# A change to a kernel

A Trainium2 kernel in raw Bass. Each change is traced through the code before it is run; then its result is given, and at the end why.

## The inputs

The reference program's inputs, by name, type and shape:

~~~text
x: float32 [64, 32, 256]
ctx_1024: float32 [64, 257, 128]
mask_BxS2_bf1: bool [64, 257]
L0_xattn_Wq: float32 [256, 2048]
L0_xattn_Wk: float32 [128, 1024]
L0_xattn_Wv: float32 [128, 1024]
L0_xattn_Wo: float32 [2048, 256]
L0_attn_Wqkv_w: float32 [768, 256]
L0_attn_Wqkv_b: float32 [768]
L0_attn_out_w: float32 [256, 256]
L0_attn_out_b: float32 [256]
L0_ffn_router_w: float32 [64, 256]
L0_ffn_w_gate: float32 [64, 256, 96]
L0_ffn_w_up: float32 [64, 256, 96]
L0_ffn_w_down: float32 [64, 96, 256]
L1_xattn_Wq: float32 [256, 2048]
L1_xattn_Wk: float32 [128, 2048]
L1_xattn_Wv: float32 [128, 2048]
L1_xattn_Wo: float32 [2048, 256]
L1_xattn_gq: float32 [128]
L1_xattn_gk: float32 [128]
L1_attn_wq_codes: float32 [256, 2048]
L1_attn_wq_scales: float32 [8, 2048]
L1_attn_bq: float32 [2048]
L1_attn_wk_codes: float32 [256, 2048]
L1_attn_wk_scales: float32 [8, 2048]
L1_attn_bk: float32 [2048]
L1_attn_wv_codes: float32 [256, 2048]
L1_attn_wv_scales: float32 [8, 2048]
L1_attn_bv: float32 [2048]
L1_attn_wo_codes: float32 [2048, 256]
L1_attn_wo_scales: float32 [64, 256]
L1_attn_bo: float32 [256]
L1_ffn_gate_w: float32 [256, 8]
L1_ffn_fc1_w: float32 [8, 256, 256]
L1_ffn_fc1_b: float32 [8, 256]
L1_ffn_fc2_w: float32 [8, 256, 256]
L1_ffn_fc2_b: float32 [8, 256]
L1_ffn_alpha: float32 [8]
~~~

## The kernel

This version passes the check below. Parts that the changes do not touch are left out, as marked.

~~~python
from contextlib import ExitStack
import concourse.bass as bass
from concourse import mybir
ALU = mybir.AluOpType
ACT = mybir.ActivationFunctionType
F32 = mybir.dt.float32
U32 = mybir.dt.uint32
AX_X = mybir.AxisListType.X
P = 128
B, T, D = 64, 32, 256
S2, DC = 257, 128
H, HD = 16, 128
# ... lines 13 to 17 left out
TOP = 2
NC = D // P
NT = B * T // P
BT = P // T
# ... lines 22 to 31 left out
DENSE = 2
RT = NT - DENSE
ROOM = RT * P
TILES = TOP * RT + E1 - 1
# ... lines 36 to 42 stand in the diff
    def __call__(self, ins, alone=False):
        self.n += 1
        ins.then_inc(self.sem, 1)
        self.eng.wait_ge(self.sem, self.base + self.n)
        if alone:
            apart(self.eng, self.passed)
def apart(eng, passed):
    eng.sem_inc(passed, 1)
# ... lines 51 to 53 left out
    def sb(self, name, shape, dt=F32):
        return self.ctx.enter_context(self.nc.sbuf_tensor(f"{self.name}_{name}", shape, dt))
    def ps(self, name, shape=(P, 512), dt=F32):
        return self.ctx.enter_context(self.nc.psum_tensor(f"{self.name}_{name}_ps", list(shape), dt))
    def sem(self, name):
        handle = self.ctx.enter_context(self.nc.semaphore(f"{self.name}_{name}"))
        self.sems.append(handle)
        return handle
# ... lines 62 to 71 left out
def begin(nc, I, x_sb, ident, folded):
    with ExitStack() as ctx:
        sc = Scope(nc, ctx, "in")
# ... lines 75 to 85 left out
        def _(sp):
# ... lines 87 to 92 left out
            sp.dma_start(x_sb[:, 0:NT, :], I["x"].rearrange("(n b) t d -> (b t) n d", b=BT)).then_inc(x_loaded, 16)
# ... lines 94 to 145 left out
class KeyNorms:
# ... lines 147 to 149 left out
    def __init__(self, sc, ident, ctxT, wk, stats, sums, rk_dram, chunks, banks=NQ, spans=(), groups=()):
        self.ident, self.ctxT, self.wk, self.stats, self.sums, self.rk_dram = ident, ctxT, wk, stats, sums, rk_dram
# ... lines 152 to 166 left out
    def rows(c):
# ... lines 168 to 170 left out
    def keys(self, pe, c):
        n = self.rows(c)
# ... lines 173 to 178 left out
    def turn(self, pe, j):
# ... lines 180 to 183 left out
        for c in range(a, b):
            n = self.rows(c)
            ins = pe.transpose(self.rk_ps[0:H, (c - a) * P:(c - a) * P + n], self.sums[0:n, c, :], self.ident[0:n, 0:n])
        ins.then_inc(self.rk_turned, 1)
    def square(self, act, c):
        n = self.rows(c)
# ... lines 190 to 196 left out
    def root(self, act, k, from_act=True):
        a, b = self.spans[k]
        n = self.rows(b - 1)
# ... lines 200 to 211 left out
    def stat(self, dve, c, q):
        n, m = self.rows(c), self.order[c] * self.NQ + q
# ... lines 214 to 221 left out
    def add_up(self, dve, k, first=None, from_dve=True):
        a, b = self.spans[k]
        first = self.first if first is None else first
        n = self.rows(b - 1)
# ... lines 226 to 233 left out
        to = self.sums[0:n, a:b, :].rearrange("p c (h q e) -> p c q e h", q=2, e=2)
# ... lines 235 to 238 left out
    def invert(self, dve, j, roots):
        a, b = self.groups[j]
        n = self.rows(b - 1)
# ... lines 242 to 263 left out
def cross_attention(nc, I, layer, x_sb, ident, ctxT, folded, spare, rk_dram, last_cols, pairs, slots_all=None,
                    weights_all=None, slot_out=None, after=None, head=None, slot_rows=None, held=None):
    with ExitStack() as ctx:
        sc = Scope(nc, ctx, f"xa{layer}")
# ... lines 268 to 275 left out
        RING, SCALES = (8, 4) if layer else (4, 2)
        ROWS = 8
# ... lines 278 to 280 left out
        KB = S2 // P
# ... lines 282 to 304 left out
        if layer == 0:
# ... lines 306 to 310 left out
            rows, last_rows = held[:, :].rearrange("p (n k d) -> p n k d", n=ROWS, k=KB), sc.sb("last_rows", [B, DC])
# ... lines 312 to 329 left out
        last_ready, rows_loaded, ones_set = sc.sem("last_ready"), sc.sem("rows_loaded"), sc.sem("ones_set")
        passed, act_passed, pool_passed = sc.sem("passed"), sc.sem("act_passed"), sc.sem("pool_passed")
# ... lines 332 to 343 left out
        scored, exped = sc.sem("scored"), sc.sem("exped")
# ... lines 345 to 351 left out
        def _(sp):
            if layer == 0:
                sp.dma_start(mask_rows[:, :], I["mask_BxS2_bf1"]).then_inc(rows_loaded, 16)
# ... lines 355 to 361 left out
                def store(item, b):
                    sp.wait_ge(ctx_kept, item + 1)
                    to = pairs[bass.ds(item, 1), :, :].rearrange("a p n -> p (a n)")
                    sp.dma_start(to[:, 0:S2], ctxT[:, bass.ds(item * S2, S2)]).then_inc(columns_stored, 16)
# ... lines 366 to 371 left out
                def clear(n):
                    sp.dma_start(parts[bass.ds(n, 1), :, :].rearrange("a p d -> p (a d)"), zeros).then_inc(cleared, 16)
# ... lines 374 to 426 left out
        def _(pe):
# ... lines 428 to 443 left out
            def turn_ctx(i, b):
                at, half = b % ROWS, b % 2
                pe.wait_ge(keys_loaded[at], (i * (NB // ROWS) + b // ROWS) * 32 + 32)
# ... lines 447 to 463 left out
            def score(i, s):
# ... lines 465 to 471 left out
                pe.matmul(score_ps[s % 2][:, 0:S2], qT[:, b, r * HR:(r + 1) * HR, :].rearrange("p h t -> p (h t)"),
                          columns[:, b % RING, :] if layer else ctxT[:, bass.ds((i * NB + b) * S2, S2)], start=True, stop=True).then_inc(scored, 1)
# ... lines 474 to 492 left out
            def project(i, t, heads):
                if heads.start == 0:
                    pe.wait_ge(mix_kept, i * NB + (t + 1) * BT)
# ... lines 496 to 650 left out
        def _(dve):
# ... lines 652 to 661 left out
            def normalize(g):
                dve.wait_ge(rstd_ready, g + 1)
                dve.wait_ge(x_turned, g)
                for t in range(G):
                    dve.tensor_scalar(xn[:, t, :], x_sb[:, bass.ds(g * G + t, 1), :], mv[:, t, 0:1], rstd[:, t:t + 1],
                                      ALU.subtract, ALU.mult).then_inc(normed, 1)
# ... lines 668 to 675 left out
            def weigh(i, s):
# ... lines 677 to 689 left out
                dve.wait_ge(scored, i * ST + s + 1)
# ... lines 691 to 712 left out
            def add(i, t):
                dve.wait_ge(projected, i * G + t + 1)
                tile = x_sb[:, bass.ds(i * G + t, 1), :].rearrange("p a d -> p (a d)")
                dve.tensor_tensor(tile, tile, misc_ps[t][:, 0:D], ALU.add).then_inc(added, 1)
# ... lines 717 to 771 left out
            if layer == 0:
                dve.wait_ge(rows_loaded, 16)
# ... lines 774 to 801 left out
        def _(pool):
# ... lines 803 to 862 left out
            def next_places(g):
# ... lines 864 to 867 left out
                pool.tensor_copy(places[:, :, :], slots_all[:, bass.ds(g * G, G), :]).then_inc(placed, 1)
                pool.wait_ge(placed, g)
                apart(pool, pool_passed)
            def gather(rows):
                for n in rows:
                    t, k = n // K0, n % K0
                    pool.indirect_dma_start(out=got[:, t, k, :], out_offset=None, in_=slot_out,
                                            in_offset=bass.IndirectOffsetOnAxis(ap=places[:, t, k:k + 1], axis=0),
# ... lines 876 to 917 left out
def self_attention(nc, I, x_sb, ident, folded, wk_next, router):
    with ExitStack() as ctx:
        sc = Scope(nc, ctx, "sa0")
# ... lines 921 to 938 left out
        passed, dve_chain, pool_chain = sc.sem("passed"), sc.sem("dve_chain"), sc.sem("pool_chain")
# ... lines 940 to 942 left out
        v_made, v_kept, scored, based = sc.sem("v_made"), sc.sem("v_kept"), sc.sem("scored"), sc.sem("based")
# ... lines 944 to 952 left out
        def tile_of(n):
            return x_sb[:, bass.ds(n, 1), :].rearrange("p a d -> p (a d)")
# ... lines 955 to 971 left out
        def _(pe):
# ... lines 973 to 991 left out
            def score(n, odd):
# ... lines 993 to 996 left out
                for c in range(NC):
                    for b in range(BT):
                        q = slice(b * T, (b + 1) * T)
                        pe.matmul(score_ps[odd][q, c * HC:(c + 1) * HC, :], qkT[:, odd, c, q],
                                  k_heads[:, odd, c * HC:(c + 1) * HC, q], start=True, stop=True).then_inc(scored, 1)
# ... lines 1002 to 1062 left out
        def _(act):
# ... lines 1064 to 1071 left out
            def keep_v(n, odd):
                if not isinstance(n, int) or n > 1:
                    act.wait_ge(mixed, BT * (n - 1))
# ... lines 1075 to 1112 left out
        def _(dve):
            LINKS = 4
            FIRST = 7
            def stats_of(n, link):
                row_stats(dve, tile_of(n), stats, mv, link).then_inc(var_ready, 1)
            def normalize(n):
                dve.wait_ge(rstd_ready, n + 1)
                dve.wait_ge(x_turned, n)
                dve.tensor_scalar(xn[:, :], tile_of(n), mv[:, 0:1], rstd[:, 0:1], ALU.subtract, ALU.mult).then_inc(normed, 1)
            def shift(n, odd, link):
                dve.wait_ge(scored, NC * BT * (n + 1))
# ... lines 1124 to 1126 left out
                dve.tensor_tensor(blocks[:, odd, :, :], score_ps[odd][:, :, :], per_head(top[:, :]), ALU.subtract).then_inc(shifted, 1)
            def flip(n, odd, link):
                if not isinstance(n, int) or n > 1:
                    dve.wait_ge(mixed, BT * (n - 1))
# ... lines 1131 to 1135 left out
            def divide(n, odd):
                dve.wait_ge(mix_turned, n)
                dve.wait_ge(mixed, BT * (n + 1))
# ... lines 1139 to 1141 left out
            def add(n):
                dve.wait_ge(based, n + 1)
                dve.wait_ge(projected, n + 1)
                dve.tensor_tensor(tile_of(n), tile_of(n), out_ps[:, 0:D], ALU.add).then_inc(added, 1)
# ... lines 1146 to 1173 left out
        def _(pool):
# ... lines 1175 to 1189 left out
            def add_bias(n):
                pool.wait_ge(normed, n + 1)
                apart(pool, passed)
                pool.tensor_tensor(tile_of(n), tile_of(n), bias_out[:, :], ALU.add).then_inc(based, 1)
            def mask_keys(n, odd):
                for c in range(NC):
                    if not isinstance(n, int) or n > 1:
                        pool.wait_ge(scored, NC * BT * (n - 1))
# ... lines 1198 to 1215 left out
def route(nc, I, x_sb, ident, router, slots_all, weights_all, slot_rows, norms_of, w_in, w_out, next_loads):
    with ExitStack() as ctx:
        sc = Scope(nc, ctx, "rt")
        RING = 4
# ... lines 1220 to 1223 left out
        prob, rest, chosen, before = (sc.sb(n, [P, E0]) for n in ("prob", "rest", "chosen", "before"))
# ... lines 1225 to 1233 left out
        passed, dve_chain, pool_chain = sc.sem("passed"), sc.sem("dve_chain"), sc.sem("pool_chain")
# ... lines 1235 to 1239 left out
        scattered = [sc.pool_dma_sem(f"scattered{p}") for p in range(RING)]
# ... lines 1241 to 1313 left out
        def _(dve):
# ... lines 1315 to 1320 left out
            def normalize(n):
                dve.wait_ge(rstd_ready, n + 1)
                if n >= RING:
                    dve.wait_ge(scattered[n % RING], n // RING * (16 * K0))
                dve.tensor_scalar(xn[:, n % RING, :], x_sb[:, n, :], mv[:, n % 2, 0:1], rstd[:, n % 2:n % 2 + 1],
                                  ALU.subtract, ALU.mult).then_inc(normed, 1)
# ... lines 1327 to 1340 left out
            def place(n):
# ... lines 1342 to 1348 left out
                if n > 1:
                    dve.wait_ge(scattered[(n - 2) % RING], ((n - 2) // RING + 1) * (16 * K0))
# ... lines 1351 to 1391 left out
        def _(pool):
# ... lines 1393 to 1401 left out
            def scale_of(n):
# ... lines 1403 to 1406 left out
                at = slice(n % 2, n % 2 + 1)
                link(pool.tensor_scalar(rstd[:, at], mv[:, n % 2, 1:2], LN_EPS, None, ALU.add))
                pool.tensor_tensor(rstd[:, at], rstd[:, at], minus_half[:, :], ALU.pow).then_inc(rstd_ready, 1)
            def scatter(n):
                pool.wait_ge(places_ready, n + 1)
                apart(pool, passed)
                for k in range(K0):
                    pool.indirect_dma_start(out=slot_rows, out_offset=bass.IndirectOffsetOnAxis(ap=places[:, n % 2, k:k + 1], axis=0),
                                            in_=xn[:, n % RING, :], in_offset=None, bounds_check=SLOTS - 1, oob_is_err=False
                                            ).then_inc(scattered[n % RING], 16)
# ... lines 1417 to 1424 left out
            for u in range(RING):
                pool.wait_ge(scattered[u], NT // RING * (16 * K0))
# ... lines 1427 to 1429 left out
LATE_CHUNKS = 2
EXPERT_CHUNKS = E0 // 2 // 4 * sum(TURN_CHUNKS) + LATE_CHUNKS
ROOTED = 100
BRIDGE = ROUTE_CHUNKS + EXPERT_CHUNKS
# ... lines 1434 to 1443 left out
def experts(nc, I, ident, slot_rows, slot_out, norms_of, w_in, w_out, part_in):
    with ExitStack() as ctx:
        sc = Scope(nc, ctx, "ex")
        BUF = EXPERT_RING
# ... lines 1448 to 1450 left out
        rows = sc.sb("rows", [P, BUF, D])
# ... lines 1452 to 1462 left out
        rows_loaded, loaded = [sc.sem(f"rows_loaded{n}") for n in range(BUF)], [sc.sem(f"loaded{n}") for n in range(BUF)]
# ... lines 1464 to 1467 left out
        out_made, out_kept, passed = sc.sem("out_made"), sc.sem("out_kept"), sc.sem("passed")
# ... lines 1469 to 1472 left out
        late = range(BRIDGE - LATE_CHUNKS, BRIDGE)
# ... lines 1474 to 1480 left out
        def _(sp):
            loads = expert_loads(sp, I, w_in, w_out)
            def load_rows(t):
                sp.dma_start(rows[:, t % BUF, :], slot_rows[t * P:(t + 1) * P, :]).then_inc(rows_loaded[t % BUF], 16)
# ... lines 1485 to 1491 left out
        def _(pe):
            def turn(t):
                pe.wait_ge(rows_loaded[t % BUF], t // BUF * 16 + 16)
# ... lines 1495 to 1626 left out
def first_rows(sc, xn=None):
# ... lines 1628 to 1630 left out
def bridge(nc, I, x_sb, ident, ctxT, slots_all, weights_all, slot_out, wk, wv, wo, gains, norms_of, folded, wq, head):
    with ExitStack() as ctx:
        sc = Scope(nc, ctx, "br")
# ... lines 1634 to 1645 left out
        passed, added = sc.sem("passed"), [sc.sem(f"added{u}") for u in range(G)]
# ... lines 1647 to 1656 left out
        assert EARLY + 3 == len(groups) and [c for h in CHUNKS for c in CHUNKS[h]] == list(range(BRIDGE, ALL_CHUNKS))
# ... lines 1658 to 1663 left out
        def _(pe):
            def turn_head(h):
                at, ps = slice(h * HD, (h + 1) * HD), turned_ps[h % 2]
                if h > 1:
                    pe.wait_ge(wT_ready, h - 1)
                for c in range(NC):
                    pe.transpose(ps[:, c * P:(c + 1) * P], wq[:, c, at], ident[:, :])
                pe.transpose(ps[:, 2 * P:3 * P], wk[:, at], ident[:, :])
                pe.transpose(ps[:, 3 * P:4 * P], wv[:, at], ident[:, :]).then_inc(turned, 1)
# ... lines 1673 to 1707 left out
        def _(dve):
# ... lines 1709 to 1719 left out
            def add(k, t):
                if k == 0:
                    dve.wait_ge(gathered[t], 16 * K0)
                else:
                    dve.wait_ge(added[t], k)
                dve.scalar_tensor_tensor(out=x_sb[:, t, :], in0=got[:, t, k, :], scalar=weights_all[:, t * K0 + k:t * K0 + k + 1],
                                         in1=x_sb[:, t, :], op0=ALU.mult, op1=ALU.add).then_inc(added[t], 1)
# ... lines 1727 to 1748 left out
            for t in range(G):
                dve.wait_ge(var_ready, t + 1)
                dve.tensor_scalar(head["xn"][:, t, :], x_sb[:, t, :], head["mv"][:, t, 0:1], head["rstd"][:, t:t + 1],
                                  ALU.subtract, ALU.mult).then_inc(normed, 1)
            assert FIRST_ADD + SPREAD < H
        @block.gpsimd
        def _(pool):
            for t in range(G + 1):
                to = got[:, t] if t < G else next_rows(ctxT)[:, 0]
                apart(pool, passed)
                for k in range(K0):
                    pool.indirect_dma_start(out=to[:, k, :], out_offset=None, in_=slot_out,
                                            in_offset=bass.IndirectOffsetOnAxis(ap=slots_all[:, t, k:k + 1], axis=0),
# ... lines 1762 to 1771 left out
        sc = Scope(nc, ctx, "moe")
# ... lines 1773 to 1796 left out
class fp4_weights:
    def __init__(self, I, big, spare):
        self.I = I
# ... lines 1800 to 1818 left out
    def load_scales(self, sp, m, loaded):
        PARTS = P // FP4_ROWS
        name, g = self.pieces[m]
        chunks, cols = self.place(name, g)
        rows = self.I[f"L1_attn_{name}_scales"].rearrange("(c b) n -> b c n", b=PARTS)
        for b in range(PARTS):
            sp.dma_start(self.scale_slot(m)[b * FP4_ROWS:(b + 1) * FP4_ROWS, :, :],
                         rows[b][chunks, cols].partition_broadcast(FP4_ROWS)).then_inc(loaded, 16)
def self_attention_fp4(nc, I, x_sb, ident, weights, ahead, w, q, expert_rows, expert_ids):
    with ExitStack() as ctx:
        sc = Scope(nc, ctx, "sa1")
        G = 4
        NG = H // G
        S = 2
        NP = NT // S
# ... lines 1834 to 1851 left out
        passed, dve_chain, pool_chain = sc.sem("passed"), sc.sem("dve_chain"), sc.sem("pool_chain")
        var_ready, rstd_ready, normed = sc.sem("var_ready"), sc.sem("rstd_ready"), sc.sem("normed")
        x_turned, xnT_ready = sc.sem("x_turned"), sc.sem("xnT_ready")
        q_made, q_kept, k_made, k_kept, v_made, v_kept = (sc.sem(n) for n in (
            "q_made", "q_kept", "k_made", "k_kept", "v_made", "v_kept"))
# ... lines 1857 to 1863 stand in the diff
        best, pair, codes = (sc.sb("r_" + n, [P, S, E1]) for n in ("best", "pair", "codes"))
        before, picked = sc.sb("r_before", [P, E1]), sc.sb("r_picked", [P, S * TOP, E1])
        low, r_sum = sc.sb("r_low", [P, S]), sc.sb("r_sum", [P, 4, S])
        places = sc.sb("r_places", [P, S, TOP], U32)
        number, numbers, no_one = sc.sb("number", [P, S, TOP]), sc.sb("numbers", [P, S, TOP], U32), sc.sb("no_one", [P, EXPERT_ROWS // P], U32)
        held, started = sc.sb("held", [P, E1, RT]), sc.sb("started", [P, 4, 2 * E1])
        passed_by, owner, passed_tiles, start_tile = sc.sb("passed_by", [P, TILES, E1]), sc.sb("owner", [P, TILES]), sc.sb(
            "passed_tiles", [P, TILES]), sc.sb("start_tile", [P, TILES])
# ... lines 1872 to 1874 left out
        r_const_step, r_consts_ready, r_pool_chain, gate_loaded, rows_ahead = (sc.sem(n) for n in (
            "r_const_step", "r_consts_ready", "r_pool_chain", "gate_loaded", "rows_ahead"))
        scattered = sc.pool_dma_sem("scattered")
        no_one_set, ids_cleared = sc.sem("no_one_set"), sc.sem("ids_cleared")
        route_ps, r_turn_ps = sc.ps("route"), sc.ps("r_turn")
# ... lines 1880 to 1885 left out
        assert NG == SA_GROUPS
        @block.sync
        def _(sp):
# ... lines 1889 to 1896 left out
            sp.dma_start(expert_ids.rearrange("(p n) a -> p (n a)", p=P), no_one[:, :]).then_inc(ids_cleared, 16)
# ... lines 1898 to 1903 left out
            sp.wait_ge(q_made, NS * NP)
            sp.dma_start(*every_b_load).then_inc(ahead_loaded, 16)
            sp.wait_ge(ahead_loaded, 16 * len(ahead[2:]))
# ... lines 1907 to 1917 stand in the diff
                pe.wait_ge(normed, S * (p + 1))
                pe.wait_ge(xnT_ready, p)
                for t in range(S):
# ... lines 1921 to 1956 left out
            def score(p, t):
# ... lines 1958 to 1960 left out
                for h in range(H):
                    for b in range(BT):
                        q, at = slice(b * T, (b + 1) * T), slice(t * P + b * T, t * P + (b + 1) * T)
                        ins = pe.matmul(score_ps[t][q, h, :], qT[:, h, at], kT[:, h, at], start=True, stop=True)
                        if h == H - 1:
                            ins.then_inc(scored, 1)
            def mix(p, t, last):
# ... lines 1968 to 1970 left out
                for g in range(NG):
# ... lines 1972 to 1978 left out
                        pe.wait_ge(mix_kept, NG * (n - 1) + 3 + g)
                    for j in range(G):
                        h = g * G + j
# ... lines 1982 to 1993 stand in the diff
                pe.wait_ge(r_placed, p)
                for t in range(S):
                    for c in range(NC):
                        ins = pe.matmul(logits[:, t, :], r_xnT[:, c, t, :], w["gate_w"][:, c, :], start=(c == 0), stop=(c == NC - 1))
# ... lines 1998 to 2006 left out
            def total():
                pe.wait_ge(r_placed, NP - 1)
# ... lines 2009 to 2026 left out
            def iteration(i, route):
# ... lines 2028 to 2030 left out
                if route:
                    turn_routed(i - 1)
# ... lines 2033 to 2041 left out
                for t in range(S):
                    score(i + 1, t)
            iteration(0, False)
            pe.wait_ge(gate_loaded, 32)
# ... lines 2046 to 2052 stand in the diff
            mix(NP - 1, 1, True)
            total()
            project_out(NP - 1, 1)
        @block.scalar
        def _(act):
# ... lines 2058 to 2061 left out
            def keep_k(p, m):
                act.wait_ge(scored, S * BT * p)
# ... lines 2064 to 2089 left out
            def keep_routed(p):
                act.wait_ge(r_turned, p + 1)
                act.wait_ge(r_routed, p)
                act.activation(r_xnT[:, :, :, :], r_turn_ps[:, :].rearrange("p (c t n) -> p c t n", c=NC, t=S), ACT.Copy).then_inc(r_xnT_ready, 1)
# ... lines 2094 to 2110 left out
            with act.Fori(1, NP - 1) as i:
                iteration(i, True)
            exp(NT - S, 0)
            keep_routed(NP - 2)
            exp(NT - S + 1, 1)
            exp_routed(NP - 2)
        @block.vector
        def _(dve):
            PLAIN_LINKS, LINKS = 12, 19
            def tile_of(n):
                return x_sb[:, bass.ds(n, 1), :].rearrange("p a d -> p (a d)")
            def stats_of(p, link):
                for t in range(S):
                    link(dve.bn_stats(stats[:, t, :], tile_of(S * p + t)), alone=True)
                    dve.bn_aggr(mv[:, t, :], stats[:, t, :]).then_inc(var_ready, 1)
            def normalize(p):
                dve.wait_ge(rstd_ready, p + 1)
                dve.wait_ge(x_turned, p)
                for t in range(S):
                    dve.tensor_scalar(xn[:, t, :], tile_of(S * p + t), mv[:, t, 0:1], rstd[:, t:t + 1], ALU.subtract, ALU.mult
# ... lines 2131 to 2133 left out
            def keep_q(p, m):
                dve.wait_ge(scored, S * BT * p)
# ... lines 2136 to 2138 left out
            def shift(p, t, link):
                n = S * p + t
                dve.wait_ge(scored, BT * n + BT)
                link(dve.tensor_reduce(top[:, t, :], score_ps[t][:, :, :], AX_X, ALU.max))
                dve.wait_ge(probsT_ready, S * p)
                dve.tensor_tensor(blocks[:, t, :, :], score_ps[t][:, :, :], per_head(top[:, t, :]), ALU.subtract).then_inc(shifted, 1)
# ... lines 2145 to 2149 left out
            def turn_probs(p, t):
                dve.wait_ge(mixed, NG * (S * p + t))
                for b in range(BT):
# ... lines 2153 to 2160 left out
            def add(n, link):
                link(dve.tensor_tensor(tile_of(n), tile_of(n), bias_out[:, :], ALU.add))
                dve.wait_ge(projected, n + 1)
                dve.tensor_tensor(tile_of(n), tile_of(n), out_ps[:, 0:D], ALU.add).then_inc(added, 1)
            def stats_routed(p, link):
                for t in range(S):
# ... lines 2167 to 2178 stand in the diff
                dve.tensor_reduce(low[:, :], logits, AX_X, ALU.max, negate=True).then_inc(r_shifted, 1)
            def choose(p, link):
                dve.wait_ge(r_exped, p + 1)
# ... lines 2182 to 2186 left out
                link(dve.tensor_copy(pair[:, :, 0:TOP], best[:, :, 0:TOP]), alone=True)
# ... lines 2188 to 2191 left out
                link(dve.tensor_reduce(r_sum[:, 2, :], pair[:, :, 0:TOP], AX_X, ALU.add))
# ... lines 2193 to 2195 left out
            def place(p, link):
# ... lines 2197 to 2205 left out
                dve.tensor_scalar(places[:, :, :], codes[:, :, 0:TOP], -1.0, None, ALU.add).then_inc(r_placed, 1)
                for t in range(S):
                    for k in range(TOP):
                        ins = dve.scalar_tensor_tensor(
                            out=picked[:, t * TOP + k, :], in0=code[:, t, :], scalar=codes[:, t, k:k + 1], in1=gate[:, t, :],
                            op0=ALU.is_equal, op1=ALU.mult, accum_out=q["gates"][:, bass.ds((p * S + t) * TOP + k, 1)])
                link(ins)
            def list_tiles(link):
# ... lines 2214 to 2219 left out
                link(dve.tensor_tensor(passed_by[:, :, :], tile_number[:, :].unsqueeze(2).broadcast_to([P, TILES, E1]),
                                       started[:, 3, E1:].unsqueeze(1).broadcast_to([P, TILES, E1]), ALU.is_ge))
                link(dve.tensor_reduce(owner[:, :], passed_by[:, :, :], AX_X, ALU.add))
                link(dve.tensor_tensor(passed_by[:, :, :], passed_by[:, :, :],
                                       started[:, 0, E1:].unsqueeze(1).broadcast_to([P, TILES, E1]), ALU.mult))
                link(dve.tensor_reduce(passed_tiles[:, :], passed_by[:, :, :], AX_X, ALU.add))
                link(dve.scalar_tensor_tensor(out=start_tile[:, :], in0=owner[:, :], scalar=float(RT), in1=passed_tiles[:, :],
                                              op0=ALU.mult, op1=ALU.subtract))
                link(dve.tensor_tensor(start_tile[:, :], start_tile[:, :], tile_number[:, :], ALU.add))
                link(dve.tensor_scalar(q["tiles"][:, 0, 0:TILES], owner[:, :], float(E1 - 1), None, ALU.min))
                dve.tensor_scalar(q["tiles"][:, 1, 0:TILES], start_tile[:, :], float(P), None, ALU.mult).then_inc(listed, 1)
            dve.memset(before[:, :], 0.0).then_inc(r_const_step, 1)
            dve.memset(pair[:, :, :], -2.0).then_inc(r_const_step, 1)
            dve.memset(q["tiles"][:, :, :], 0)
# ... lines 2234 to 2243 left out
            def iteration(i, route, base):
# ... lines 2245 to 2263 left out
                if route:
                    normalize_routed(i - 1)
# ... lines 2266 to 2276 left out
                assert link.n == (LINKS + PLAIN_LINKS if route else PLAIN_LINKS), link.n
# ... lines 2278 to 2280 left out
            dve.wait_ge(gate_loaded, 32)
            with dve.Fori(1, NP - 1) as i:
                iteration(i, True, (i - 1) * (PLAIN_LINKS + LINKS) + 2 * S + PLAIN_LINKS)
# ... lines 2284 to 2290 stand in the diff
            shift_routed(NP - 2)
            for g in range(NG):
# ... lines 2293 to 2304 stand in the diff
            pool.memset(minus_half[:, :], -0.5).then_inc(half_set, 1)
            pool.wait_ge(half_set, 1)
            def scale_of(p):
                link = Chain(pool, pool_chain, p, passed)
                pool.wait_ge(var_ready, S * (p + 1))
                apart(pool, passed)
# ... lines 2311 to 2327 left out
            pool.iota(tile_number[:, :], pattern=[[1, TILES]], base=0, channel_multiplier=0,
                      allow_small_or_imprecise_dtypes=True).then_inc(r_const_step, 1)
            pool.iota(number[:, :, :], pattern=[[P, S], [ROOM, TOP]], base=-S * P, channel_multiplier=1,
# ... lines 2331 to 2334 left out
                               pattern=[[1, P]], channel_multiplier=-1).then_inc(r_consts_ready, 1)
            def scale_routed(p):
                link = Chain(pool, r_pool_chain, p, passed)
                pool.wait_ge(r_var_ready, S * (p + 1))
# ... lines 2339 to 2351 stand in the diff
            scale_of(2)
            pool.wait_ge(ids_cleared, 16)
            with pool.Fori(1, NP - 1) as i:
                scale_of(i + 2)
# ... lines 2356 to 2362 stand in the diff
             fc2_b=sc.sb("fc2_b", [E1, D]), every_b=big[:, 0:E1 * D].rearrange("p (e d) -> p e d", e=E1),
             fc1=sc.sb("fc1", [P, E1, NC, F1]), fc2=spare[:, :].rearrange("p (e c d) -> p e c d", e=E1, c=F1 // P))
    loads = [(w["gate_w"][:, :, :], I["L1_ffn_gate_w"].rearrange("(c p) e -> p c e", p=P)),
# ... lines 2366 to 2372 left out
def expert_queue(sc):
    return dict(ids=sc.sb("ids", [P, TILES], U32), gates=sc.sb("gates", [P, RT * TOP]),
                tiles=sc.sb("tiles", [P, 2, LIST], mybir.dt.int32), rows=sc.sb("rows", [P, ROWS_AHEAD, D]))
def per_tile(x, n=E1):
    return x.unsqueeze(2).broadcast_to([P, DENSE, n])
def last_experts(nc, I, x_sb, ident, out, w, q, expert_rows, expert_ids, expert_out):
    with ExitStack() as ctx:
        sc = Scope(nc, ctx, "ff1")
        FC = F1 // P
        KEPT = 3
        GT = DENSE
        fc1, fc2, fc1_b, fc2_b, every_b, gate_w, alpha = (w[n] for n in ("fc1", "fc2", "fc1_b", "fc2_b", "every_b", "gate_w", "alpha"))
        rows, tiles, ids = q["rows"], q["tiles"], q["ids"]
        rowsT, mid, hidden = sc.sb("rowsT", [P, 2, NC, P]), sc.sb("mid", [P, 2, F1]), sc.sb("hidden", [P, 2, FC, GT * P])
        kept = sc.sb("kept", [P, KEPT, D])
        got = sc.sb("got", [P, TOP, RT, D])
# ... lines 2389 to 2393 left out
        turn_ps, hidden_ps = sc.ps("turn"), sc.ps("hidden")
        mid_ps = [sc.ps(f"mid{b}", [P, FC, GT * P]) for b in range(2)]
        out_ps = [sc.ps(f"out{b}", [P, GT, D]) for b in range(2)]
# ... lines 2397 to 2402 stand in the diff
        rows_turned, rowsT_ready, mid_made, mid_kept, mid_turned, hidden_ready, out_made, out_kept = (sc.sem(n) for n in (
            "rows_turned", "rowsT_ready", "mid_made", "mid_kept", "mid_turned", "hidden_ready", "out_made", "out_kept"))
        half_set, pair_set, passed, dve_chain, pool_chain = (sc.sem(n) for n in ("half_set", "pair_set", "passed", "dve_chain", "pool_chain"))
# ... lines 2406 to 2413 left out
        TURN_X, ROUTE, TURN_WEIGHTS = 6, 10, 20
        def bank(e):
            return (TILES + e) % 2
# ... lines 2417 to 2428 stand in the diff
            for c in range(RT // 2):
                for k in range(TOP):
                    sp.dma_start(got[:, k, 2 * c:2 * c + 2, :], sent[:, k, 2 * c:2 * c + 2, :]).then_inc(got_loaded[c], 16)
            result = out.rearrange("(n b) t d -> (b t) n d", b=BT)
# ... lines 2433 to 2442 left out
        def _(pe):
            owners = {}
            def load_owners(j):
                found = nc.values_load_multi_w_load_instructions(tiles[0:1, 0, j:j + 4], engines=(mybir.EngineType.PE,),
                                                                 min_val=0, max_val=E1 - 1)[1]
# ... lines 2448 to 2455 stand in the diff
                    ins = pe.transpose(turn_ps[:, c * P:(c + 1) * P], rows[:, j % ROWS_AHEAD, c * P:(c + 1) * P], ident[:, :])
                ins.then_inc(rows_turned, 1)
            def first(j):
# ... lines 2459 to 2461 left out
                for c in range(NC):
                    ins = pe.matmul(mid_ps[j % 2][:, 0, :], rowsT[:, j % 2, c, :],
                                    fc1[:, bass.ds(owners[j], 1), c, :].rearrange("p a f -> p (a f)"), start=(c == 0), stop=(c == NC - 1))
# ... lines 2465 to 2472 left out
            def second(j):
# ... lines 2474 to 2476 left out
                for f in range(FC):
                    ins = pe.matmul(out_ps[j % 2][:, 0, :], hidden[:, j % 2, f, 0:P],
                                    fc2[:, bass.ds(owners[j], 1), f, :].rearrange("p a d -> p (a d)"), start=(f == 0), stop=(f == FC - 1))
# ... lines 2480 to 2498 left out
            def dense_first(e):
                if e < 2:
                    pe.wait_ge(mid_kept, TILES - 1 + e)
# ... lines 2502 to 2508 left out
            def bias():
                pe.wait_ge(weightT_ready, 1)
                pe.wait_ge(hidden_ready, TILES)
# ... lines 2512 to 2514 left out
            def dense_second(e):
                pe.wait_ge(d_hidden, e + 1)
                if e < 2:
                    pe.wait_ge(out_kept, TILES - 1 + e)
# ... lines 2519 to 2527 left out
            for j in range(TILES):
                first(j)
                if j + 1 < TILES:
# ... lines 2531 to 2537 left out
                if j % 4 == 3 and j + 1 < TILES:
# ... lines 2539 to 2542 left out
            second(TILES - 2)
            dense_first(0)
            second(TILES - 1)
# ... lines 2546 to 2552 left out
        def _(act):
            def keep_rows(j):
                act.wait_ge(rows_turned, j + 1)
# ... lines 2556 to 2559 left out
            def gelu(j):
                owner = act.value_load(tiles[0:1, 0, j:j + 1], min_val=0, max_val=E1 - 1)
# ... lines 2562 to 2564 left out
                for f in range(FC):
                    ins = act.activation(hidden[:, j % 2, f, 0:P], hidden_ps[:, f * P:(f + 1) * P], ACT.Gelu,
                                         bias=fc1_b[:, bass.ds(owner, 1), f:f + 1].rearrange("p a f -> p (a f)"))
                ins.then_inc(hidden_ready, 1)
            def dense_gelu(e):
                if e < 2:
                    act.wait_ge(out_made, TILES - 1 + e)
# ... lines 2572 to 2579 left out
            for j in range(TILES):
                if j + 1 < TILES:
# ... lines 2582 to 2596 left out
        def _(dve):
# ... lines 2598 to 2603 left out
            def keep_out(j):
                owner = dve.value_load(tiles[0:1, 0, j:j + 1], min_val=0, max_val=E1 - 1)
                dve.wait_ge(out_made, j + 1)
                if j >= KEPT:
                    dve.wait_ge(kept_sent[j % KEPT], 16 * (j // KEPT))
                dve.tensor_tensor(kept[:, j % KEPT, :], out_ps[j % 2][:, 0, :],
                                  every_b[:, bass.ds(owner, 1), :].rearrange("p a d -> p (a d)"), ALU.add).then_inc(out_kept, 1)
# ... lines 2611 to 2613 left out
            def normalize(t):
                dve.wait_ge(rstd_ready, 1)
                dve.tensor_scalar(xn[:, t, :], x_sb[:, RT + t, :], mv[:, t, 0:1], rstd[:, t:t + 1], ALU.subtract, ALU.mult
                                  ).then_inc(normed, 1)
            def shift():
# ... lines 2619 to 2621 left out
                dve.tensor_tensor(prob[:, :, :], logits, per_tile(top[:, :]), ALU.subtract).then_inc(shifted, 1)
            def find_best():
# ... lines 2624 to 2630 left out
                link(dve.tensor_copy(pair[:, :, 0:TOP], best[:, :, 0:TOP]), alone=True)
            def weigh():
# ... lines 2633 to 2635 left out
                link(dve.tensor_reduce(total[:, :], pair[:, :, 0:TOP], AX_X, ALU.add))
# ... lines 2637 to 2645 left out
            def add(e):
                dve.wait_ge(d_out, e + 1)
                for t in range(GT):
                    if e:
                        dve.wait_ge(d_added, e * GT + t - 1)
                    else:
                        dve.wait_ge(based, t + 1)
                    dve.scalar_tensor_tensor(out=x_sb[:, RT + t, :], in0=out_ps[bank(e)][:, t, :], scalar=weight[:, t, e:e + 1],
                                             in1=x_sb[:, RT + t, :], op0=ALU.mult, op1=ALU.add).then_inc(d_added, 1)
            def combine(t):
                dve.wait_ge(got_loaded[t // 2], 16 * TOP)
                for k in range(TOP):
                    ins = dve.scalar_tensor_tensor(out=x_sb[:, t, :], in0=got[:, k, t, :], scalar=q["gates"][:, t * TOP + k:t * TOP + k + 1],
                                                   in1=x_sb[:, t, :], op0=ALU.mult, op1=ALU.add)
                    if k + 1 < TOP:
# ... lines 2661 to 2663 left out
            for j in range(TILES):
# ... lines 2665 to 2677 left out
            for j in range(TILES - 2, TILES):
# ... lines 2679 to 2688 left out
        def _(pool):
            link = Chain(pool, pool_chain, 0, passed)
            pool.memset(minus_half[:, :], -0.5).then_inc(half_set, 1)
            pool.wait_ge(half_set, 1)
            pool.wait_ge(var_ready, GT)
            apart(pool, passed)
# ... lines 2695 to 2702 stand in the diff
                                        in_=kept[:, j % KEPT, :], in_offset=None, bounds_check=TOP * ROOM - 1, oob_is_err=False
                                        ).then_inc(kept_sent[j % KEPT], 16)
            for n in range(KEPT):
                pool.wait_ge(kept_sent[n], 16 * ((TILES - 1 - n) // KEPT + 1))
def build(nc, I, out):
    with ExitStack() as ctx:
        sc = Scope(nc, ctx, "all")
        x_sb, ident = sc.sb("x", [P, NT + 2, D]), sc.sb("ident", [P, P])
# ... lines 2711 to 2713 left out
        with ExitStack() as cross:
# ... lines 2715 to 2718 left out
            pairs = nc.dram_tensor("pairs", (B, P, PAIR), F32).ap()
# ... lines 2720 to 2736 left out
        expert_rows = pairs.rearrange("b p n -> (b p n)")[0:EXPERT_ROWS * D].rearrange("(r d) -> r d", d=D)
        expert_ids = nc.dram_tensor("expert_ids", (EXPERT_ROWS, 1), U32).ap()
        expert_out = nc.dram_tensor("expert_out", (TOP * ROOM, D), F32).ap()
        self_attention_fp4(nc, I, x_sb, ident, sa1, loads, w, q, expert_rows, expert_ids)
        last_experts(nc, I, x_sb, ident, out, w, q, expert_rows, expert_ids, expert_out)
# ... lines 2742 to 2769 left out
~~~

## The check

Each version is built for the chip and then run in the instruction-level simulator with its race detector on. The run must end, and the outputs must be finite and agree with the reference within bounds. A version can fail by a data race, a semaphore race, a deadlock, NaN or inf, wrong values, a read of memory that it has not written, or a refusal by the build. The simulator fills memory that was never written with NaN and refuses most reads of bytes that still belong to an earlier tile.

## Change 1, to the kernel above

~~~diff
--- before.py
+++ after.py
@@ -36,7 +36,8 @@
 EXPERT_ROWS = E1 * ROOM + (E1 - 1) * P
 LIST = TILES + -TILES % 4
 NO_ONE = 65535
-ROWS_AHEAD = 5
+ROWS_AHEAD = 6
+FIRST_ROWS = 3
 class Chain:
     def __init__(self, eng, sem, base=0, passed=None):
         self.eng, self.sem, self.base, self.passed, self.n = eng, sem, base, passed, 0
@@ -1857,7 +1858,7 @@
         scored, shifted, exped, probsT_ready = (sc.sem(n) for n in ("scored", "shifted", "exped", "probsT_ready"))
         mixed, mix_kept, projected, added = (sc.sem(n) for n in ("mixed", "mix_kept", "projected", "added"))
         r_stats, r_mv, r_rstd = sc.sb("r_stats", [P, S, 6]), sc.sb("r_mv", [P, S, 2]), sc.sb("r_rstd", [P, S])
-        r_xn, r_xnT = sc.sb("r_xn", [P, S, D]), sc.sb("r_xnT", [P, NC, S, P])
+        r_xn, r_xnT = [sc.sb(f"r_xn{b}", [P, S, D]) for b in range(2)], sc.sb("r_xnT", [P, NC, S, P])
         upto, ones = sc.sb("upto", [P, P]), sc.sb("ones", [P, P])
         expert_base, block_start, tile_number = sc.sb("expert_base", [P, E1]), sc.sb("block_start", [P, RT]), sc.sb("tile_number", [P, TILES])
         prob, others, chosen, gate, code = (sc.sb("r_" + n, [P, S, E1]) for n in ("prob", "others", "chosen", "gate", "code"))
@@ -1907,11 +1908,10 @@
             sp.wait_ge(listed, 1)
             sp.wait_ge(ids_cleared, 16)
             sp.wait_ge(scattered, RT * 32 * TOP)
-            for j in range(ROWS_AHEAD):
+            for j in range(FIRST_ROWS):
                 start = sp.value_load(q["tiles"][0:1, 1, j:j + 1], min_val=0, max_val=EXPERT_ROWS - P)
                 sp.dma_start(q["rows"][:, j, :], expert_rows[bass.ds(start, P), :]).then_inc(rows_ahead, 16)
-                sp.dma_start(q["ids"][:, j:j + 1], expert_ids[bass.ds(start, P), :]).then_inc(rows_ahead, 16)
-            sp.wait_ge(rows_ahead, 32 * ROWS_AHEAD)
+            sp.wait_ge(rows_ahead, 16 * FIRST_ROWS)
         @block.tensor
         def _(pe):
             def turn_x(p):
@@ -1982,12 +1982,12 @@
                         ins = pe.matmul(work(g % 2, P)[:, j, :], v[:, t, h * HD:(h + 1) * HD], probsT[:, h, :],
                                         start=True, stop=True)
                     ins.then_inc(mixed, 1)
-            def turn_routed(p):
+            def turn_routed(p, late=0):
                 pe.wait_ge(r_normed, S * (p + 1))
                 pe.wait_ge(r_xnT_ready, p)
                 for c in range(NC):
                     for t in range(S):
-                        ins = pe.transpose(r_turn_ps[:, (c * S + t) * P:(c * S + t + 1) * P], r_xn[:, t, c * P:(c + 1) * P], ident[:, :])
+                        ins = pe.transpose(r_turn_ps[:, (c * S + t) * P:(c * S + t + 1) * P], r_xn[late][:, t, c * P:(c + 1) * P], ident[:, :])
                 ins.then_inc(r_turned, 1)
             def choose_experts(p):
                 pe.wait_ge(r_xnT_ready, p + 1)
@@ -2046,7 +2046,7 @@
             pe.wait_ge(r_consts_ready, 1)
             with pe.Fori(1, NP - 1) as i:
                 iteration(i, True)
-            turn_routed(NP - 2)
+            turn_routed(NP - 2, 1)
             choose_experts(NP - 2)
             mix(NP - 1, 0, True)
             project_out(NP - 1, 0, NP - 2)
@@ -2167,12 +2167,13 @@
                     dve.wait_ge(added, S * p + t + 1)
                     link(dve.bn_stats(r_stats[:, t, :], tile_of(S * p + t)), alone=True)
                     dve.bn_aggr(r_mv[:, t, :], r_stats[:, t, :]).then_inc(r_var_ready, 1)
-            def normalize_routed(p):
+            def normalize_routed(p, late=0):
                 dve.wait_ge(r_rstd_ready, p + 1)
-                dve.wait_ge(scattered, p * (32 * TOP * S))
-                apart(dve, passed)
+                if not late:
+                    dve.wait_ge(scattered, p * (32 * TOP * S))
+                    apart(dve, passed)
                 for t in range(S):
-                    dve.tensor_scalar(r_xn[:, t, :], tile_of(S * p + t), r_mv[:, t, 0:1], r_rstd[:, t:t + 1], ALU.subtract, ALU.mult
+                    dve.tensor_scalar(r_xn[late][:, t, :], tile_of(S * p + t), r_mv[:, t, 0:1], r_rstd[:, t:t + 1], ALU.subtract, ALU.mult
                                       ).then_inc(r_normed, 1)
             def shift_routed(p):
                 dve.wait_ge(r_routed, p + 1)
@@ -2284,7 +2285,7 @@
             link = Chain(dve, dve_chain, (NP - 2) * (PLAIN_LINKS + LINKS) + 2 * S + PLAIN_LINKS, passed)
             stats_routed(NP - 2, link)
             shift(NP - 1, 0, link)
-            normalize_routed(NP - 2)
+            normalize_routed(NP - 2, 1)
             divide(NP - 1, 0, link)
             shift(NP - 1, 1, link)
             turn_probs(NP - 1, 0)
@@ -2293,12 +2294,13 @@
                 keep_mix(NT - 2, g)
             choose(NP - 2, link)
             divide(NP - 1, 1, link)
+            dve.wait_ge(scattered, (NP - 2) * (32 * TOP * S))
             place(NP - 2, link)
             turn_probs(NP - 1, 1)
             for g in range(NG):
                 keep_mix(NT - 1, g)
+            add(NT - 2, link)
             list_tiles(link)
-            add(NT - 2, link)
             add(NT - 1, link)
         @block.gpsimd
         def _(pool):
@@ -2339,13 +2341,15 @@
                 apart(pool, passed)
                 link(pool.tensor_scalar(r_rstd[:, :], r_mv[:, :, 1], LN_EPS, None, ALU.add))
                 pool.tensor_tensor(r_rstd[:, :], r_rstd[:, :], minus_half[:, :], ALU.pow).then_inc(r_rstd_ready, 1)
-            def scatter(p):
+            def scatter(p, late=0):
                 pool.wait_ge(r_placed, p + 1)
+                if not late:
+                    pool.wait_ge(scored, S * BT * (p + 3))
                 apart(pool, passed)
                 for t in range(S):
                     for k in range(TOP):
                         at = bass.IndirectOffsetOnAxis(ap=places[:, t, k:k + 1], axis=0)
-                        pool.indirect_dma_start(out=expert_rows, out_offset=at, in_=r_xn[:, t, :], in_offset=None,
+                        pool.indirect_dma_start(out=expert_rows, out_offset=at, in_=r_xn[late][:, t, :], in_offset=None,
                                                 bounds_check=E1 * ROOM - 1, oob_is_err=False).then_inc(scattered, 16)
                         pool.indirect_dma_start(out=expert_ids, out_offset=at, in_=numbers[:, t, k:k + 1], in_offset=None,
                                                 bounds_check=E1 * ROOM - 1, oob_is_err=False).then_inc(scattered, 16)
@@ -2356,7 +2360,7 @@
                 scale_routed(i - 1)
                 scatter(i - 1)
             scale_routed(NP - 2)
-            scatter(NP - 2)
+            scatter(NP - 2, 1)
             pool.wait_ge(scattered, RT * 32 * TOP)
 def expert_weights(nc, sc, I, big, spare):
     w = dict(gate_w=sc.sb("gate_w", [P, NC, E1]), alpha=sc.sb("alpha", [P, E1]), fc1_b=sc.sb("fc1_b", [P, E1, F1 // P]),
@@ -2397,6 +2401,7 @@
         x_ps, route_ps = sc.ps("x", [P, NC, GT, P]), sc.ps("route")
         bias_ps = hidden_ps[:, :].rearrange("p (t d) -> p t d", t=GT)
         rows_loaded = [sc.sem(f"rows_loaded{n}") for n in range(ROWS_AHEAD)]
+        ids_loaded = [sc.sem(f"ids_loaded{n}") for n in range(ROWS_AHEAD)]
         kept_sent = [sc.pool_dma_sem(f"kept_sent{n}") for n in range(KEPT)]
         got_loaded = [sc.sem(f"got_loaded{c}") for c in range(RT // 2)]
         warmed = sc.sb("warmed", [P, 1])
@@ -2417,12 +2422,22 @@
         @block.sync
         def _(sp):
             def load(j):
-                sp.wait_ge(rows_turned, j - ROWS_AHEAD + 1)
+                if j >= ROWS_AHEAD:
+                    sp.wait_ge(rows_turned, j - ROWS_AHEAD + 1)
                 start = sp.value_load(tiles[0:1, 1, j:j + 1], min_val=0, max_val=EXPERT_ROWS - P)
                 sp.dma_start(rows[:, j % ROWS_AHEAD, :], expert_rows[bass.ds(start, P), :]).then_inc(rows_loaded[j % ROWS_AHEAD], 16)
-                sp.dma_start(ids[:, j:j + 1], expert_ids[bass.ds(start, P), :]).then_inc(rows_loaded[j % ROWS_AHEAD], 16)
-            for j in range(ROWS_AHEAD, TILES):
+            def load_ids(j):
+                if j >= ROWS_AHEAD:
+                    sp.wait_ge(kept_sent[j % KEPT], 16 * ((j - ROWS_AHEAD) // KEPT + 1))
+                start = sp.value_load(tiles[0:1, 1, j:j + 1], min_val=0, max_val=EXPERT_ROWS - P)
+                sp.dma_start(ids[:, j:j + 1], expert_ids[bass.ds(start, P), :]).then_inc(ids_loaded[j % ROWS_AHEAD], 16)
+            assert ROWS_AHEAD % KEPT == 0
+            for j in range(FIRST_ROWS, ROWS_AHEAD):
                 load(j)
+            for j in range(ROWS_AHEAD, TILES + FIRST_ROWS + 3):
+                if j < TILES:
+                    load(j)
+                load_ids(j - FIRST_ROWS - 3)
             for n in range(KEPT):
                 sp.wait_ge(kept_sent[n], 16 * ((TILES - 1 - n) // KEPT + 1))
             sent = expert_out.rearrange("(k t p) d -> p k t d", k=TOP, p=P)
@@ -2448,8 +2463,8 @@
                 for m in range(4):
                     owners[j + m] = found[m]
             def turn_rows(j):
-                if j >= ROWS_AHEAD:
-                    pe.wait_ge(rows_loaded[j % ROWS_AHEAD], 32 * (j // ROWS_AHEAD))
+                if j >= FIRST_ROWS:
+                    pe.wait_ge(rows_loaded[j % ROWS_AHEAD], 16 * (j // ROWS_AHEAD + (j % ROWS_AHEAD >= FIRST_ROWS)))
                 if j:
                     pe.wait_ge(rowsT_ready, j)
                 for c in range(NC):
@@ -2695,8 +2710,7 @@
             link(pool.tensor_scalar(rstd[:, :], mv[:, :, 1], LN_EPS, None, ALU.add))
             pool.tensor_tensor(rstd[:, :], rstd[:, :], minus_half[:, :], ALU.pow).then_inc(rstd_ready, 1)
             for j in range(TILES):
-                if j >= ROWS_AHEAD:
-                    pool.wait_ge(rows_loaded[j % ROWS_AHEAD], 32 * (j // ROWS_AHEAD))
+                pool.wait_ge(ids_loaded[j % ROWS_AHEAD], 16 * (j // ROWS_AHEAD + 1))
                 pool.wait_ge(out_kept, j + 1)
                 apart(pool, passed)
                 pool.indirect_dma_start(out=expert_out, out_offset=bass.IndirectOffsetOnAxis(ap=ids[:, j:j + 1], axis=0),
~~~

### Trace

1. Hunks, in order.
 - Constants: `ROWS_AHEAD` 5 to 6, new `FIRST_ROWS = 3`. `rows` in `expert_queue` becomes [P, 6, 256].
 - `r_xn` becomes a list of two [P, 2, 256] tiles.
 - sa1 sync: three row loads instead of five row and id pairs; the wait becomes 16 * 3.
 - PE `turn_routed(p, late)` and its tail call.
 - DVE `normalize_routed(p, late)`, without the `scattered` wait when late; the tail call.
 - DVE tail: `dve.wait_ge(scattered, (NP - 2) * ...)` before `place`; `add(NT - 2)` ahead of `list_tiles`.
 - Pool `scatter(p, late)`: extra wait on `scored` when not late; the tail call.
 - ff1: new `ids_loaded[6]`; SP `load` and `load_ids`; the PE `turn_rows` wait; the Pool wait on ids.

2. Constants. NT = 16, RT = 14, S = 2, NP = 8, BT = 4, TOP = 2. Routed pairs are p = 0..6. Each `scatter(p)` issues S * TOP * 2 = 8 DMAs, so 128 counts, which equals `32 * TOP * S`. The total is 7 * 128 = 896 = `RT * 32 * TOP`, unchanged.

3. Does every user of `r_xn` pick the right tile? In the loop i = 1..6, pairs 0..5 use `r_xn[0]` through the default `late=0`. Pair 6 uses `normalize_routed(NP - 2, 1)`, `turn_routed(NP - 2, 1)` and `scatter(NP - 2, 1)`, all on `r_xn[1]`. PE waits `r_normed` >= 14, reached by the late normalize. Pool waits `r_placed` >= 7, and `place(6)` follows that normalize on DVE and depends on PE's routed results. `r_xn[1]` has one writer and no earlier reader, so dropping the wait leaves no overwrite of bytes in flight.

4. Did the dropped wait also protect `places` and `numbers`, which the indirect DMAs of `scatter(5)` read? It did. It now stands before `place(6)` as `dve.wait_ge(scattered, 768)`, six scatters in full. `places` is written in `place`. The writer of `numbers` is in omitted lines (`choose` or `place`), so only `places` is closed by a printed line; the printed parts of `choose` write `pair` and `r_sum`, which no DMA reads. Partial counts cannot fool the wait: `scatter(6)` needs `r_placed` 7, which comes after it, so only pairs 0..5 can contribute, and 768 is their full sum. The Trainium skill's DMA page warns that two DMAs sharing a semaphore can fill each other's count; a full sum avoids that.

5. Can that wait hang? `scatter(5)` needs `r_placed` 6 from iteration 6 and `scored` >= 8 * 8 = 64. `scored` gets BT = 4 per tile, 8 per pair; PE iteration 6 ends with `score(7, t)`, which brings 64. Reached.

6. The new Pool wait inside the loop. In iteration i, `scatter(i - 1)` waits 8 * (i + 2), meaning scores of pairs 0..i+1. PE gives these at the end of its iteration i. Does that score need Pool work placed behind the wait? Pool's next items are `scale_of(i + 3)` and `scale_routed(i)`. Score of pair i+1 needs the scale of i+1, done earlier, and `scale_of(i + 2)` and `scale_routed(i - 1)` precede the scatter in the same iteration. DVE's `normalize_routed(i - 1)` waits 128 * (i - 1), scatters 0..i-2, and the newest of these waits only for score of pair i. Trip i = 1: `scatter(0)` waits 24, pairs 0..2; DVE waits `scattered` >= 0. Trip i = 3: `scatter(2)` waits 40, pair 4; DVE waits 256, scatters 0 and 1, the latter gated by 32, pair 3, finished in PE iteration 2. Trip 6: 64, as above. No cycle. All increments of `scored` come from PE in order.

7. The DVE tail swap. `add(14)` waits `projected` >= 15, from `project_out(NP - 1, 0, ...)`, which PE issues before `mix(NP - 1, 1, True)` and `total()`. `list_tiles` uses what `total()` makes. Moving `add(14)` earlier makes it wait on earlier PE work, and it can only release `project_out(7, 1)` sooner. `keep_mix(NT - 1, g)` still precedes both. The chain numbers follow the order of calls, and the link total is the same. No value passes between `add(14)` (x, `out_ps`) and `list_tiles` (`owner`, `tiles`).

8. sa1 sync. Three DMAs add 48 to `rows_ahead`, and the wait is 16 * 3 = 48. They follow the waits on `listed`, `ids_cleared` and the full `scattered`. Slots 0..2 are written.

9. Row counts in ff1. Slots 3, 4, 5 are loaded for j = 3, 4, 5 with no wait, and nothing has read those slots. From j = 6, `load(j)` waits `rows_turned` >= j - 5, so `turn_rows(j - 6)` is done. PE waits: j = 3, 16 * (0 + 1) = 16; j = 5, 16; j = 6, slot 0, 16 * 1, its first increment in this scope; j = 8, 16; j = 9, slot 3, 32 after loads 3 and 9; j = 12, slot 0, 32 after 6 and 12. Two loads on one slot are never both in flight: load 9 waits for turn 3, which consumed load 3. For j < 3 the sa1 wait covers the rows.

10. Ids. The loop runs j = 6..TILES + 5 and calls `load_ids(0..TILES - 1)`, each column once. Pool waits `ids_loaded[j % 6]` >= 16 * (j // 6 + 1): j = 0 gives 16, j = 6 gives 32, j = 7 gives 32 on slot 1. Load 6 on slot 0 waits `kept_sent[0]` >= 16 * (0 + 1), scatter 0 finished, and Pool had consumed ids 0 before issuing it. For j = 10: `kept_sent[1]` >= 16 * (4 // 3 + 1) = 32, scatters 1 and 4; tile 4 is right because 6 % 3 = 0. Could scatter 7 contribute to that 32? `keep_out(7)` waits `kept_sent[1]` >= 32 first, and Pool's scatter 7 waits `out_kept` 8. Closed. `kept` and `ids` reads are covered likewise.

11. Does SP order make a cycle? `load_ids(m)` stands behind `load(m + 6)`, which needs turn m, and itself needs scatter m - 6, whose ids were issued six trips before. `keep_out(m)` for m >= 3 needs scatter m - 3, whose ids stand behind `load(m + 3)`, needing turn m - 3 only. PE reaches turn m - 3 well before making output m. At the last trips only ids remain, and scatter TILES - 7 is independent of them. The SP then waits for the final `kept_sent` counts, which Pool reaches. The omitted PE lines cannot want rows further ahead than the ring, as rows up to j are loaded while `load_ids(j - 6)` waits only for tile j - 12.

12. Sources. SP observed `ids_cleared` and all of `scattered` in sa1, so `expert_ids` is complete in DRAM when `load_ids` reads it. Different columns of `ids` share no bytes with a scatter's offset read.

13. Resources. `rows` grows 1 KiB and `r_xn` 2 KiB per partition; the total cannot be formed from what is printed. Six more semaphores are taken, their total unknown. SP makes about TILES more `value_load` calls, with registers whose reuse is not shown. `assert ROWS_AHEAD % KEPT == 0` holds.

14. Weighing. No printed line yields a fault. The riskiest access is the write of `places` in `place(NP - 2)` while `scatter(5)` could be reading it, closed by the moved wait for 768. Next is the `ids_loaded` reuse, closed by the `kept_sent` wait. What remains is space or registers at the build, and the unseen writer of `numbers`. The forecast is a pass.

Verdict before the run: it passes the check (chance of passing: 80 in 100).

### Result

The version passed the check. It also gave the right result on a Trainium2 chip.

## Why change 1 passed

A near version failed with a semaphore race:

~~~text
SemaphoreRace: Pool (I-22331) waits for semaphore $149 ff1_ids_loaded0 >= 16, which can be met by SP (I-18292) (incremented it to 16) and also by SP (I-18334) (incremented it to 32): on hardware the wait may pass after either.
~~~

From that version to this one:

~~~diff
--- before.py
+++ after.py
@@ -2423,16 +2423,20 @@
         def _(sp):
             def load(j):
+                if j >= ROWS_AHEAD:
+                    sp.wait_ge(rows_turned, j - ROWS_AHEAD + 1)
                 start = sp.value_load(tiles[0:1, 1, j:j + 1], min_val=0, max_val=EXPERT_ROWS - P)
-                if j >= FIRST_ROWS:
-                    if j >= ROWS_AHEAD:
-                        sp.wait_ge(rows_turned, j - ROWS_AHEAD + 1)
-                    sp.dma_start(rows[:, j % ROWS_AHEAD, :], expert_rows[bass.ds(start, P), :]).then_inc(rows_loaded[j % ROWS_AHEAD], 16)
+                sp.dma_start(rows[:, j % ROWS_AHEAD, :], expert_rows[bass.ds(start, P), :]).then_inc(rows_loaded[j % ROWS_AHEAD], 16)
+            def load_ids(j):
+                if j >= ROWS_AHEAD:
+                    sp.wait_ge(kept_sent[j % KEPT], 16 * ((j - ROWS_AHEAD) // KEPT + 1))
+                start = sp.value_load(tiles[0:1, 1, j:j + 1], min_val=0, max_val=EXPERT_ROWS - P)
                 sp.dma_start(ids[:, j:j + 1], expert_ids[bass.ds(start, P), :]).then_inc(ids_loaded[j % ROWS_AHEAD], 16)
+            assert ROWS_AHEAD % KEPT == 0
             for j in range(FIRST_ROWS, ROWS_AHEAD):
                 load(j)
-            for j in range(FIRST_ROWS):
-                load(j)
-            for j in range(ROWS_AHEAD, TILES):
-                load(j)
+            for j in range(ROWS_AHEAD, TILES + FIRST_ROWS + 3):
+                if j < TILES:
+                    load(j)
+                load_ids(j - FIRST_ROWS - 3)
             for n in range(KEPT):
                 sp.wait_ge(kept_sent[n], 16 * ((TILES - 1 - n) // KEPT + 1))
~~~

The easiest place to break is the reuse of each `ids_loaded` semaphore. Pool's first wait on slot 0 is `ids_loaded[0]` >= 16, and tile 6 later raises the same semaphore to 32.

In the near version the ids DMA sat inside `load(j)`. For j = 6 it was guarded only by `rows_turned` >= 1, which is PE's transpose of tile 0. That says nothing about Pool, nor about whether the ids of tile 0 have landed. The message names this: Pool's wait for 16 can be met by the increment to 16 or by the one to 32, which in the near version's `load(j)` are the ids of tiles 0 and 6.

The passing version moves the DMA to `load_ids(j)`, behind `sp.wait_ge(kept_sent[j % KEPT], 16 * ((j - ROWS_AHEAD) // KEPT + 1))`. For j = 6 that is `kept_sent[0]` >= 16, which only Pool's scatter of tile 0 supplies, and Pool issues it after passing its `ids_loaded` wait. For j = 10 it is 32, scatters 1 and 4. `ROWS_AHEAD % KEPT == 0` makes tile j - 6 share the `kept_sent` index of tile j.

The deciding rule, that a wait may not be satisfiable by a later increment ordered neither after the wait nor after the increments it counts, lies behind the message. The Trainium skill's DMA page gives the physical side: two DMAs in flight on one semaphore can fill each other's count.

The trace in hindsight. The forecast was right. Step 10 decided it: tile 6's ids load waits for scatter 0, and Pool passed its own ids wait before issuing that scatter. Step 11 closed the deadlock that the added wait could have caused. Step 13 miscounts: besides the six semaphores of `ids_loaded`, `rows_loaded` grows from five to six with `ROWS_AHEAD`, so seven more are taken. The slip does not touch the verdict.

The result settles the doubts of step 13 about space, semaphores and registers, and under the simulator that of step 4 about the writer of `numbers`. Step 4 rested on left-out lines there, as did step 7 for what `list_tiles` and `total()` exchange and step 11 for PE's order. Step 14 ranked `places` above the `ids_loaded` reuse; the near version's run shows the latter as a place that really broke.

To carry over. When a DMA ring gets its own per-slot semaphore, check that each reload waits on something the semaphore's own waiter produces after its wait, or on the completion of the earlier loads which that wait counts. A wait on another consumer that has itself waited for neither, here PE's `rows_turned`, does not order Pool's.
